# Layer 0 inverse deviation on GpSimd: tensor-scalar steps rewritten as tensor-tensor with constant tiles, and the GpSimd start-up block extended

A Trainium2 kernel in raw Bass, reviewed for correctness before it was run.

## The reference

~~~python
import numpy as np
import jax
import jax.numpy as jnp
def _softmax(x, axis=-1):
    return jax.nn.softmax(x, axis=axis)
def _gelu(x):
    return jax.nn.gelu(x, approximate=True)
def _silu(x):
    return jax.nn.silu(x)
def _sigmoid(x):
    return jax.nn.sigmoid(x)
def _layernorm(x, axis=-1, eps=1e-5):
    m = jnp.mean(x, axis=axis, keepdims=True)
    v = jnp.var(x, axis=axis, keepdims=True)
    return (x - m) / jnp.sqrt(v + eps)
def _scatter_add(tgt, idx, src, axis=0):
    return tgt.at[idx].add(src)
def _segment_sum(src, seg, n):
    return jax.ops.segment_sum(src, seg, n)
kernel_name = 'mk_adj_resnorm_d2_adj_256_8a5bd3'
def setup_inputs(seed: int = 0):
    np.random.seed(seed)
    _w = jnp.asarray
    def _rec_inputs():
        import jax
        import jax.numpy as jnp
        _gk = jax.random.key(seed)
        x = -0.0005207 + 1.001 * jax.random.normal(jax.random.fold_in(_gk, 1), (8, 2048, 256), jnp.float32)
        _a = jax.random.bernoulli(jax.random.fold_in(_gk, 2), 0.0078125, (2048, 2048))
        _a = jnp.logical_or(_a, jnp.swapaxes(_a, -1, -2))
        _a = jnp.logical_or(_a, jnp.eye(2048, dtype=bool))
        adj = _a.astype(jnp.int32)
        return x, adj
    x, adj = _rec_inputs()
    def _L0_gnn_setup():
        import jax, jax.numpy as jnp
        import numpy as np
        import math
        CHUNK = 256
        NUM_HEADS = 4
        EPS = 1e-05
        key = jax.random.key(seed)
        ks = jax.random.split(key, 12)
        B, N, F = (4, 2048, 256)
        x = jax.random.normal(ks[0], (B, N, F), dtype=jnp.float32)
        adj_matrix = jax.random.randint(ks[1], (N, N), 0, 2, dtype=jnp.int32)
        s = 1.0 / math.sqrt(F)
        Wq = jax.random.normal(ks[2], (F, F), dtype=jnp.float32) * s
        bq = jnp.zeros((F,), dtype=jnp.float32)
        Wk = jax.random.normal(ks[3], (F, F), dtype=jnp.float32) * s
        bk = jnp.zeros((F,), dtype=jnp.float32)
        Wv = jax.random.normal(ks[4], (F, F), dtype=jnp.float32) * s
        bv = jnp.zeros((F,), dtype=jnp.float32)
        Wo = jax.random.normal(ks[5], (F, F), dtype=jnp.float32) * s
        bo = jnp.zeros((F,), dtype=jnp.float32)
        gamma = jnp.ones((F,), dtype=jnp.float32)
        beta = jnp.zeros((F,), dtype=jnp.float32)
        return {'x': x, 'adj_matrix': adj_matrix, 'Wq': Wq, 'bq': bq, 'Wk': Wk, 'bk': bk, 'Wv': Wv, 'bv': bv, 'Wo': Wo, 'bo': bo, 'gamma': gamma, 'beta': beta}
    _L0_gnn_all = _L0_gnn_setup()
    _L0_gnn_in = {k: v for k, v in _L0_gnn_all.items() if k in ('Wq', 'bq', 'Wk', 'bk', 'Wv', 'bv', 'Wo', 'bo', 'gamma', 'beta', )}
    del _L0_gnn_all
    def _L1_gnn_setup():
        import jax, jax.numpy as jnp
        import numpy as np
        LEAKY_ALPHA = 0.2
        key = jax.random.key(seed)
        k1, k2, k3, k4 = jax.random.split(key, 4)
        B, N, Fin, Fout = (8, 2048, 256, 256)
        h = jax.random.normal(k1, (B, N, Fin), dtype=jnp.float32)
        adj = jax.random.randint(k2, (N, N), 0, 2, dtype=jnp.int32)
        W = jax.random.normal(k3, (Fin, Fout), dtype=jnp.float32) * (1.414 * (6.0 / (Fin + Fout)) ** 0.5)
        a = jax.random.normal(k4, (2 * Fout, 1), dtype=jnp.float32) * (1.414 * (6.0 / (2 * Fout + 1)) ** 0.5)
        return {'h': h, 'adj': adj, 'W': W, 'a': a}
    _L1_gnn_all = _L1_gnn_setup()
    _L1_gnn_in = {k: v for k, v in _L1_gnn_all.items() if k in ('W', 'a', )}
    del _L1_gnn_all
    return {
        "x": x,
        "adj": adj,
        "L0_gnn_Wq": _L0_gnn_in["Wq"],
        "L0_gnn_bq": _L0_gnn_in["bq"],
        "L0_gnn_Wk": _L0_gnn_in["Wk"],
        "L0_gnn_bk": _L0_gnn_in["bk"],
        "L0_gnn_Wv": _L0_gnn_in["Wv"],
        "L0_gnn_bv": _L0_gnn_in["bv"],
        "L0_gnn_Wo": _L0_gnn_in["Wo"],
        "L0_gnn_bo": _L0_gnn_in["bo"],
        "L0_gnn_gamma": _L0_gnn_in["gamma"],
        "L0_gnn_beta": _L0_gnn_in["beta"],
        "L1_gnn_W": _L1_gnn_in["W"],
        "L1_gnn_a": _L1_gnn_in["a"],
    }
def reference(x, adj, L0_gnn_Wq, L0_gnn_bq, L0_gnn_Wk, L0_gnn_bk, L0_gnn_Wv, L0_gnn_bv, L0_gnn_Wo, L0_gnn_bo, L0_gnn_gamma, L0_gnn_beta, L1_gnn_W, L1_gnn_a):
    import jax
    import jax.numpy as jnp
    def _L0_gnn_ref(x, adj_matrix, Wq, bq, Wk, bk, Wv, bv, Wo, bo, gamma, beta):
        import jax, jax.numpy as jnp
        import numpy as np
        import math
        CHUNK = 256
        NUM_HEADS = 4
        EPS = 1e-05
        B, N, Fin = x.shape
        H = NUM_HEADS
        Dout = Wq.shape[0]
        Dh = Dout // H
        Nc = N // CHUNK
        q = (x @ Wq.T + bq).reshape(B, N, H, Dh).transpose(0, 2, 1, 3)
        k = (x @ Wk.T + bk).reshape(B, N, H, Dh).transpose(0, 2, 1, 3)
        v = (x @ Wv.T + bv).reshape(B, N, H, Dh).transpose(0, 2, 1, 3)
        kc = k.reshape(B, H, Nc, CHUNK, Dh)
        vc = v.reshape(B, H, Nc, CHUNK, Dh)
        scores = jnp.einsum('bhnd,bhjcd->bhnjc', q, kc) / jnp.sqrt(jnp.asarray(Dh, dtype=q.dtype))
        scores = jnp.clip(scores, -10.0, 10.0)
        mask = adj_matrix.reshape(N, Nc, CHUNK)[None, None]
        scores = jnp.where(mask == 0, jnp.asarray(-10.0, scores.dtype), scores)
        attn = jax.nn.softmax(scores, axis=-1)
        ctx = jnp.einsum('bhnjc,bhjcd->bhnd', attn, vc)
        ctx = ctx.transpose(0, 2, 1, 3).reshape(B, N, Dout)
        out = ctx @ Wo.T + bo
        out = out + x
        mu = jnp.mean(out, axis=-1, keepdims=True)
        var = jnp.mean(jnp.square(out - mu), axis=-1, keepdims=True)
        out = (out - mu) * jax.lax.rsqrt(var + EPS) * gamma + beta
        return out
    def _L1_gnn_ref(h, adj, W, a):
        import jax, jax.numpy as jnp
        import numpy as np
        LEAKY_ALPHA = 0.2
        Fout = W.shape[1]
        Wh = jnp.einsum('bnf,fo->bno', h, W)
        a1 = a[:Fout, 0]
        a2 = a[Fout:, 0]
        s_i = Wh @ a1
        s_j = Wh @ a2
        e = jax.nn.leaky_relu(s_i[:, :, None] + s_j[:, None, :], negative_slope=LEAKY_ALPHA)
        N = Wh.shape[1]
        mask = (adj > 0) | jnp.eye(N, dtype=bool)
        e = jnp.where(mask[None, :, :], e, -jnp.inf)
        attention = jax.nn.softmax(e, axis=-1)
        attention = jnp.nan_to_num(attention, nan=0.0)
        h_prime = jnp.einsum('bij,bjo->bio', attention, Wh)
        return jax.nn.elu(h_prime)
    x = _layernorm(x + _L0_gnn_ref(x, adj, L0_gnn_Wq, L0_gnn_bq, L0_gnn_Wk, L0_gnn_bk, L0_gnn_Wv, L0_gnn_bv, L0_gnn_Wo, L0_gnn_bo, L0_gnn_gamma, L0_gnn_beta), axis=-1)
    x = _layernorm(x + _L1_gnn_ref(x, adj, L1_gnn_W, L1_gnn_a), axis=-1)
    return x
_drawn_inputs = setup_inputs
def setup_inputs(seed=0):
    import zlib
    import numpy as np
    out = dict(_drawn_inputs(seed))
    spreads = {'L0_gnn_bq': (0.0, 0.1),
     'L0_gnn_bk': (0.0, 2.0),
     'L0_gnn_bv': (0.0, 0.1),
     'L0_gnn_bo': (0.0, 0.1),
     'L0_gnn_gamma': (1.0, 0.2),
     'L0_gnn_beta': (0.0, 0.1)}
    factors = {}
    for name, (base, spread) in spreads.items():
        noise = np.random.default_rng([zlib.crc32(name.encode()), seed]).standard_normal(out[name].shape)
        drawn = base * np.exp(spread * noise) if base else spread * noise
        out[name] = jnp.asarray(drawn.astype(out[name].dtype))
    for name, factor in factors.items():
        out[name] = (out[name] * factor).astype(out[name].dtype)
    return out
~~~

## The kernel before

This version passed the check below.

Parts that the change does not touch are left out, as marked.

~~~python
from contextlib import ExitStack
import concourse.bass as bass
from concourse import mybir
ALU = mybir.AluOpType
ACT = mybir.ActivationFunctionType
F32 = mybir.dt.float32
BF16 = mybir.dt.bfloat16
I32 = mybir.dt.int32
I8 = mybir.dt.int8
P = 128
HEADS = 4
CLIP = 10.0
EPS = 1e-5
ALPHA = 0.2
BIG = 1.0e38
CW = 512
RING = 4
SEG = 256
def layer0(nc, x, xT, adjT, wqT, wkT, wvT, woT, bq, bk, bv, bo, gamma, beta, x1):
    B, N, F = x.shape
    KB = F // P
    DH = F // HEADS
    PAIRS = HEADS // 2
    JB = N // P
    NC = N // CW
    T = CW // P
    STEPS = NC * JB
    HALF = P // 2
    QUAD = P // HEADS
    HALVES = DH // QUAD
    LIM = CLIP * DH ** 0.5
    SJ = SEG // P
    SEGS = STEPS // SJ
    CSEGS = JB // SJ
    CTX_LAG, DEN_LAG, NORM_LAG = 3, 3, 5
    VU = JB // 2
    assert SJ == 2 and NC == 4 and JB == 16 and B >= 2 and HALVES == 2 and T == 4
    uses = {0: ("k", 2, 0), 1: ("k", 2, 1), 2: ("k", 3, 0), 3: ("k", 3, 1), 4: ("v", 4),
            9: ("v", 5), 10: ("v", 6), 11: ("v", 7), 12: ("q", 1, 0), 14: ("q", 1, 1),
            JB + 10: ("q", 2, 0), JB + 12: ("q", 2, 1), 2 * JB + 1: ("q", 3, 0), 2 * JB + 2: ("q", 3, 1)}
    LAST_Q = 2 * JB + 2
    uses.update({JB * c + 5 + t: ("o", t) for c in range(NC) for t in range(T)})
    NEXT = {48: ("q", 0, 0), 49: ("q", 0, 1), 52: ("k", 0, 0), 57: ("k", 0, 1), 58: ("k", 1, 0), 59: ("k", 1, 1),
            60: ("v", 0), 61: ("v", 1), 62: ("v", 2), 63: ("v", 3)}
    assert not set(uses) & set(NEXT)
    order = sorted([*uses, *NEXT])
    PRJ = len(order)
    FIRST = len(NEXT)
    LAST = B * PRJ
    def count(b, per, n=0):
        i, s = b
        return i * per + (s * per + n)
    def batch_of(d, b):
        return d[b[0] + b[1]] if b[1] else d[b[0]]
    def following(b):
        return b[0], b[1] + 1
    def back(b, n, per):
        return (b, n) if n >= 0 else ((b[0], b[1] - 1), n + per)
    def use_number(b, n, more):
        skipped = 0 if more else sum(other < n for other in NEXT)
        return count(b, PRJ, FIRST + order.index(n) - skipped)
    def use_at(b, n, more):
        if n in uses:
            return b, uses[n]
        return (following(b), NEXT[n]) if more and n in NEXT else None
    def run(engine, prologue, chunk, tail):
        prologue()
        for c in range(2):
            chunk((0, 0), c, c, True)
        with engine.Fori(0, B - 1) as i:
            for s, c in ((0, 2), (0, 3), (1, 0), (1, 1)):
                chunk((i, s), c, 2, True)
        for c in (2, 3):
            chunk((B - 1, 0), c, 2, False)
        tail((B - 1, 0))
    with ExitStack() as ctx:
        def sb(name, shape, dt=F32):
            return ctx.enter_context(nc.sbuf_tensor(name, shape, dt))
        def sem(name):
            return ctx.enter_context(nc.semaphore(name))
        clip_hi = sb("clip_hi", [P, JB, N], I8)
        x_cols = sb("x_cols", [P, KB, N])
        k_cols = sb("k_cols", [P, PAIRS, N])
        v_rows = sb("v_rows", [P, JB, F])
        q_cols = sb("q_cols", [P, 2, PAIRS, CW])
        probs = sb("probs", [P, RING, HEADS, CW])
        psums = sb("psums", [P, 2, HEADS, CW])
        inv_den = sb("inv_den", [P, 2, CW])
        seg_ctx = sb("seg_ctx", [P, 2, HALVES, CW])
        ctx_t = sb("ctx_t", [P, 2, HALVES, CW])
        x_rows = sb("x_rows", [P, 2, T, F])
        res = sb("res", [P, 2, T, F])
        wq = sb("wq", [P, KB, F])
        wk = sb("wk", [P, KB, F])
        wv = sb("wv", [P, KB, F])
        wo = sb("wo", [P, KB, F])
        bq_c = sb("bq_c", [P, PAIRS])
        bk_c = sb("bk_c", [P, PAIRS])
        bv_c = sb("bv_c", [P, HALVES])
        bv_w = sb("bv_w", [P, HALVES, P])
        bo_r = sb("bo_r", [P, F])
        gamma_r = sb("gamma_r", [P, F])
        beta_r = sb("beta_r", [P, F])
        ones = sb("ones", [P, QUAD])
        bn = sb("bn", [P, 2, T, 6])
        mv = sb("mv", [P, 2, T, 2])
        var_eps = sb("var_eps", [P, 2, T])
        tick = sb("tick", [P, 1])
        minus_half = sb("minus_half", [P, T])
        rstd = sb("rstd", [P, 2, T])
        less_mean = sb("less_mean", [P, 2, T])
        nmr = sb("nmr", [P, 2, T])
        sc_ps = ctx.enter_context(nc.psum_tensor("sc_ps", [P, PAIRS, 2, CW], F32))
        ctx_ps = ctx.enter_context(nc.psum_tensor("ctx_ps", [P, HALVES, CW], F32))
        den_ps = ctx.enter_context(nc.psum_tensor("den_ps", [P, CW], F32))
        prj_ps = ctx.enter_context(nc.psum_tensor("prj_ps", [P, CW], F32))
        s_w = sem("weights_loaded")
        s_bo = sem("bo_with_bv")
        s_adj = [sem(f"adj_loaded{i}") for i in range(4)]
        s_flag = sem("adj_flagged")
        s_ones = sem("ones_set")
        s_xT = sem("x_cols_loaded")
        s_x = [sem("x_rows_loaded0"), sem("x_rows_loaded1")]
        s_xfree = sem("x_rows_used")
        s_fill = sem("slot_filled")
        s_read = sem("slot_read")
        s_k = sem("k_ready")
        s_v = sem("v_ready")
        s_prj = sem("prj_filled")
        s_prjfree = sem("prj_read")
        s_q = sem("q_ready")
        s_exp = sem("probs_ready")
        s_pv = sem("context_added")
        s_pool = sem("segment_summed")
        s_den = sem("den_ready")
        s_ln = sem("den_logged")
        s_inv = sem("den_inverted")
        s_norm = sem("segment_normed")
        s_acc = sem("segment_added")
        s_xb = sem("x_plus_bo")
        s_xbeta = sem("x_plus_beta")
        s_bn = [sem("stats_1"), sem("stats_2")]
        s_ag = [sem("mean_var_1"), sem("mean_var_2")]
        s_ve = [sem("var_eps_1"), sem("var_eps_2")]
        s_pw = [sem("rstd_1"), sem("rstd_2")]
        s_rs = [sem("nmr_1"), sem("nmr_2")]
        s_n = [sem("normed_1"), sem("normed_2")]
        s_gam = sem("times_gamma")
        s_z = sem("plus_x")
        s_x1 = [sem("x1_stored0"), sem("x1_stored1")]
        def head_rows(hh):
            return slice(HALF * hh, HALF * hh + HALF)
        def quad(h):
            return slice(QUAD * h, QUAD * h + QUAD)
        stage = probs[:, :, :, :].rearrange("p s h i -> p s (h i)").bitcast(I32)
        adj_v = adjT.rearrange("(q a p) (c i) -> c q p a i", p=P, a=4, i=CW)
        block = ctx.enter_context(nc.Block())
        @block.sync
        def _(sp):
            for w, d in ((wk, wkT), (wv, wvT), (wq, wqT), (wo, woT)):
                sp.dma_start(w[:, :, :], d.rearrange("(k p) o -> p k o", p=P)).then_inc(s_w, 16)
            sp.dma_start(x_cols[:, :, :], xT[0].rearrange("(k p) n -> p k n", p=P)).then_inc(s_xT, 16)
            for i in range(NC * 4):
                if i >= 4:
                    sp.wait_ge(s_flag, 2 * (i - 3))
                sp.dma_start(stage[:, i % 4, :].rearrange("p (a i) -> p a i", a=4),
                             adj_v[i // 4, i % 4]).then_inc(s_adj[i % 4], 16)
            def load_rows(b, c):
                sp.wait_ge(s_xfree, count(b, NC, c + 1))
                sp.dma_start(x_rows[:, c % 2, :, :], batch_of(x, b)[c * CW:(c + 1) * CW, :]
                             .rearrange("(t p) f -> p t f", p=P)).then_inc(s_x[c % 2], 16)
            def store_x1(b, c):
                sp.wait_ge(s_n[1], count(b, NC * T, (c + 1) * T))
                sp.dma_start(batch_of(x1, b)[c * CW:(c + 1) * CW, :].rearrange("(t p) f -> p t f", p=P),
                             res[:, c % 2, :, :]).then_inc(s_x1[c % 2], 16)
            def chunk(b, c, prev, more):
                if prev == 2:
                    store_x1(*back(b, c - 2, NC))
                load_rows(b, c)
                if c == 2 and more:
                    sp.wait_ge(s_prj, use_number(b, LAST_Q, more) + 1)
                    sp.dma_start(x_cols[:, :, :], batch_of(xT, following(b))
                                 .rearrange("(k p) n -> p k n", p=P)).then_inc(s_xT, 16)
            def tail(b):
                store_x1(b, NC - 2)
                store_x1(b, NC - 1)
                for s in s_x1:
                    sp.wait_ge(s, 16 + 16 * B * NC // 2)
            run(sp, lambda: None, chunk, tail)
        @block.gpsimd
        def _(pool):
            pool.memset(ones[:, :], 1.0).then_inc(s_ones, 1)
            pool.memset(minus_half[:, :], -0.5).then_inc(s_ones, 1)
            pool.wait_ge(s_ones, 2)
            pool.sem_inc(s_acc, 2)
            for s in s_rs:
                pool.sem_inc(s, 1)
            pool.sem_inc(s_pool, RING)
            def inverse_deviation(b, c, which):
                pool.wait_ge(s_ag[which], count(b, NC * T, T * (c + 1)))
                pool.tensor_scalar(var_eps[:, which, :], mv[:, which, :, 1], EPS, None, ALU.add)\
                    .then_inc(s_ve[which], 1)
                pool.wait_ge(s_ve[which], count(b, NC, c + 1))
                pool.tensor_tensor(rstd[:, which, :], var_eps[:, which, :], minus_half[:, :], ALU.pow)\
                    .then_inc(s_pw[which], 1)
                pool.tensor_scalar(less_mean[:, which, :], mv[:, which, :, 0], -1.0, None, ALU.mult)\
                    .then_inc(s_pw[which], 1)
                pool.wait_ge(s_pw[which], count(b, 2 * NC, 2 * (c + 1)))
                pool.tensor_tensor(nmr[:, which, :], less_mean[:, which, :], rstd[:, which, :], ALU.mult)\
                    .then_inc(s_rs[which], 1)
            def sum_segment(b, q):
                pool.wait_ge(s_den, count(b, SEGS, q + 1))
                for p in range(PAIRS):
                    pair = slice(2 * p, 2 * p + 2)
                    pool.wait_ge(s_exp, count(b, PAIRS * STEPS, PAIRS * (SJ * q + 1) + p + 1))
                    pool.tensor_tensor(psums[:, q % 2, pair, :], probs[:, (SJ * q) % RING, pair, :],
                                       probs[:, (SJ * q + 1) % RING, pair, :], ALU.add).then_inc(s_pool, 1)
            def add_segment(b, q):
                c, k = divmod(q, CSEGS)
                pool.wait_ge(s_norm, count(b, SEGS, 2 + q + 1))
                pool.wait_ge(s_acc, count(b, SEGS, 2 + q))
                if k == 0:
                    pool.sem_inc(s_acc, 1)
                    return
                pool.tensor_tensor(ctx_t[:, c % 2, :, :], ctx_t[:, c % 2, :, :], seg_ctx[:, q % 2, :, :],
                                   ALU.add).then_inc(s_acc, 1)
            def chunk(b, c, prev, more):
                for k in range(CSEGS):
                    q = c * CSEGS + k
                    if prev or q >= 2:
                        add_segment(*back(b, q - 2, SEGS))
                    sum_segment(b, q)
                    if k == 4 and prev:
                        inverse_deviation(*back(b, c - 1, NC), 0)
                    if k == 1 and prev == 2:
                        inverse_deviation(*back(b, c - 2, NC), 1)
            def tail(b):
                inverse_deviation(b, NC - 2, 1)
                for q in range(SEGS - 2, SEGS):
                    add_segment(b, q)
                inverse_deviation(b, NC - 1, 0)
                inverse_deviation(b, NC - 1, 1)
            run(pool, lambda: None, chunk, tail)
        @block.scalar
        def _(act):
            for t, d in ((bo_r, bo), (gamma_r, gamma), (beta_r, beta)):
                act.dma_start(t[:, :], d.partition_broadcast(P)).then_inc(s_w, 16)
            with nc.allow_non_contiguous_dma(reason="256 biases, once"):
                act.dma_start(bq_c[:, :], bq.rearrange("(k p) -> p k", p=P)).then_inc(s_w, 16)
                act.dma_start(bk_c[:, :], bk.rearrange("(k p) -> p k", p=P)).then_inc(s_w, 16)
                act.dma_start(bv_c[:, :], bv.rearrange("(z p) -> p z", p=P)).then_inc(s_w, 16)
            act.preload_act_table_set("natural_log_exp_and_others")
            act.wait_ge(s_w, 160)
            def take_k(b, c, p):
                act.activation(k_cols[:, p, c * CW:(c + 1) * CW], prj_ps[:, :], ACT.Identity,
                               bias=bk_c[:, p:p + 1]).then_inc(s_k, 1)
                act.wait_ge(s_k, count(b, PAIRS * NC, PAIRS * c + p + 1))
                act.sem_inc(s_prjfree, 1)
            def take_q(b, c, p):
                act.activation(q_cols[:, c % 2, p, :], prj_ps[:, :], ACT.Identity,
                               bias=bq_c[:, p:p + 1]).then_inc(s_q, 1)
                act.wait_ge(s_q, count(b, PAIRS * NC, PAIRS * c + p + 1))
                act.sem_inc(s_prjfree, 1)
            def take_v(b, g):
                act.activation(v_rows[:, 2 * g:2 * g + 2, :], prj_ps[:, :].rearrange("p (t f) -> p t f", f=F),
                               ACT.Copy).then_inc(s_v, 1)
                act.wait_ge(s_v, count(b, VU, g + 1))
                act.sem_inc(s_prjfree, 1)
            def take(of, use, number):
                kind, *which = use
                if kind in "kqv":
                    act.wait_ge(s_prj, number + 1)
                if kind == "v":
                    take_v(of, *which)
                if kind == "k":
                    take_k(of, *which)
                if kind == "q":
                    take_q(of, *which)
            def norm(b, c, t, which):
                if t == 0:
                    act.wait_ge(s_rs[which], count(b, NC, 1 + c + 1))
                    if which == 1:
                        act.wait_ge(s_z, count(b, 2 * NC, 2 * c + 2))
                act.activation(res[:, c % 2, t, :], res[:, c % 2, t, :], ACT.Identity,
                               scale=rstd[:, which, t:t + 1], bias=nmr[:, which, t:t + 1])\
                   .then_inc(s_n[which], 1)
            def invert(b, q):
                act.wait_ge(s_den, count(b, SEGS, 2 + q + 1))
                act.wait_ge(s_norm, count(b, SEGS, q + 1))
                act.activation(inv_den[:, q % 2, :], den_ps[:, :], ACT.Ln).then_inc(s_ln, 1)
                act.wait_ge(s_ln, count(b, SEGS, 1 + q + 1))
                act.activation(inv_den[:, q % 2, :], inv_den[:, q % 2, :], ACT.Exp, scale=-1.0)\
                   .then_inc(s_inv, 1)
            def prologue():
                for u, n in enumerate(NEXT):
                    take((0, 0), NEXT[n], u)
            def chunk(b, c, prev, more):
                for j in range(JB):
                    n = c * JB + j
                    for p in range(PAIRS):
                        pair = slice(2 * p, 2 * p + 2)
                        act.wait_ge(s_read, count(b, PAIRS * STEPS, 2 + PAIRS * n + p + 1))
                        act.activation(probs[:, n % RING, pair, :], probs[:, n % RING, pair, :], ACT.Exp,
                                       scale=DH ** -0.5).then_inc(s_exp, 1)
                        at = PAIRS * j + p
                        if prev and at in (23, 24, 25, 26):
                            norm(*back(b, c - 1, NC), at - 23, 0)
                        if prev == 2 and at in (9, 10, 11, 12):
                            norm(*back(b, c - 2, NC), at - 9, 1)
                    used = use_at(b, n, more)
                    if used:
                        take(*used, use_number(b, n, more))
                    if n % SJ == 1 and (prev or n >= DEN_LAG):
                        at, m = back(b, n - DEN_LAG, STEPS)
                        invert(at, m // SJ)
            def tail(b):
                invert(b, SEGS - 1)
                for t in range(T):
                    norm(b, NC - 2, t, 1)
                for which in range(2):
                    for t in range(T):
                        norm(b, NC - 1, t, which)
            run(act, prologue, chunk, tail)
        @block.tensor
        def _(pe):
            pe.sem_inc(s_pv, RING)
            pe.sem_inc(s_den, 2)
            pe.sem_inc(s_ln, 1)
            pe.wait_ge(s_w, 160)
            pe.wait_ge(s_ones, 1)
            def project(b, use, number):
                kind, *which = use
                pe.wait_ge(s_prjfree, number + 1)
                if kind == "k":
                    c, p = which
                    for k in range(KB):
                        last = pe.matmul(prj_ps[:, :], wk[:, k, p * P:(p + 1) * P],
                                         x_cols[:, k, c * CW:(c + 1) * CW], start=(k == 0), stop=(k == KB - 1))
                if kind == "q":
                    c, p = which
                    for k in range(KB):
                        last = pe.matmul(prj_ps[:, :], wq[:, k, p * P:(p + 1) * P],
                                         x_cols[:, k, c * CW:(c + 1) * CW], start=(k == 0), stop=(k == KB - 1))
                if kind == "v":
                    g, = which
                    for t in range(2):
# ... lines 347 to 350 left out
                if kind == "o":
                    (at, c), t = b, which[0]
                    if t == 0:
                        pe.wait_ge(s_acc, count(at, SEGS, 2 + CSEGS * (c + 1)))
                    for z in range(HALVES):
                        last = pe.matmul(prj_ps[:, 0:F], ctx_t[:, c % 2, z, t * P:(t + 1) * P], wo[:, z, :],
# ... lines 357 to 391 left out
            def prologue():
# ... lines 393 to 398 left out
                for u, n in enumerate(NEXT):
                    project(None, NEXT[n], u)
                pe.wait_ge(s_bo, HALVES + 2)
            def chunk(b, c, prev, more):
                for j in range(JB):
# ... lines 404 to 406 left out
                    if used:
# ... lines 408 to 414 left out
                        elif use[1] == 0:
                            pe.wait_ge(s_prjfree, use_number(b, n, more) + 1)
                            pe.sem_inc(s_prj, T)
                    if n % SJ == 1 and (prev or n >= DEN_LAG):
                        at, m = back(b, n - DEN_LAG, STEPS)
# ... lines 420 to 431 left out
        def _(dve):
            dve.sem_inc(s_read, 2)
            dve.sem_inc(s_prjfree, 1)
            dve.sem_inc(s_norm, 2)
            dve.sem_inc(s_xfree, 2)
            for s in s_x1:
                dve.sem_inc(s, 16)
            def bias_with_bv():
                dve.wait_ge(s_ones, 1)
                for z in range(HALVES):
                    dve.tensor_scalar(bv_w[:, z, :].rearrange("p (g m) -> p g m", g=P // QUAD),
                                      ones[:, None, :].broadcast_to([P, P // QUAD, QUAD]),
                                      bv_c[:, z:z + 1], float(CSEGS), ALU.mult, ALU.mult).then_inc(s_bo, 1)
                dve.wait_ge(s_bo, HALVES + 1)
                dve.tensor_tensor(bo_r[:, :], den_ps[:, 0:F], bo_r[:, :], ALU.add).then_inc(s_bo, 1)
            def normalise(b, q):
                c, k = divmod(q, CSEGS)
# ... lines 449 to 452 left out
                else:
                    dve.wait_ge(s_acc, count(b, SEGS, q + 1))
                    to = seg_ctx[:, q % 2, :, :]
                dve.tensor_tensor(to, ctx_ps[:, :, :], inv_den[:, q % 2, :][:, None, :].broadcast_to([P, HALVES, CW]),
                                  ALU.mult).then_inc(s_norm, 1)
            def add_bo(b, c, half):
                two = slice(2 * half, 2 * half + 2)
# ... lines 460 to 462 left out
                dve.tensor_tensor(res[:, c % 2, two, :], x_rows[:, c % 2, two, :],
                                  bo_r[:, None, :].broadcast_to([P, 2, F]), ALU.add).then_inc(s_xb, 1)
            def add_beta(b, c, half):
                two = slice(2 * half, 2 * half + 2)
                dve.wait_ge(s_xb, count(b, 2 * NC, 2 * c + 2))
                dve.tensor_tensor(x_rows[:, c % 2, two, :], x_rows[:, c % 2, two, :],
                                  beta_r[:, None, :].broadcast_to([P, 2, F]), ALU.add).then_inc(s_xbeta, 1)
            def add_projection(b, c, t, number):
                dve.wait_ge(s_prj, number + 1)
                dve.wait_ge(s_xb, count(b, 2 * NC, 2 * c + 2))
                dve.tensor_tensor(res[:, c % 2, t, :], prj_ps[:, 0:F], res[:, c % 2, t, :], ALU.add)\
                   .then_inc(s_prjfree, 1)
                dve.wait_ge(s_prjfree, 1 + number + 1)
# ... lines 476 to 479 left out
            def variance(b, c, which):
# ... lines 481 to 483 left out
                for t in range(T):
                    dve.bn_aggr(mv[:, which, t, :], bn[:, which, t, :]).then_inc(s_ag[which], 1)
            def times_gamma(b, c, half):
                two = slice(2 * half, 2 * half + 2)
                dve.wait_ge(s_n[0], count(b, NC * T, T * c + 2 * (half + 1)))
                dve.tensor_tensor(res[:, c % 2, two, :], res[:, c % 2, two, :],
                                  gamma_r[:, None, :].broadcast_to([P, 2, F]), ALU.mult).then_inc(s_gam, 1)
            def add_x(b, c, half):
                two = slice(2 * half, 2 * half + 2)
                dve.wait_ge(s_gam, count(b, 2 * NC, 2 * c + 1 + half))
                dve.wait_ge(s_xbeta, count(b, 2 * NC, 2 * c + 1 + half))
                dve.tensor_tensor(res[:, c % 2, two, :], res[:, c % 2, two, :],
                                  x_rows[:, c % 2, two, :], ALU.add).then_inc(s_z, 1)
                if half == 1:
                    dve.wait_ge(s_z, count(b, 2 * NC, 2 * c + 2))
                    dve.sem_inc(s_xfree, 1)
            def clip_piece(i):
                c, q = divmod(i, 4)
                dve.wait_ge(s_adj[i % 4], 16 * (i // 4 + 1))
                piece = stage[:, i % 4, :]
                dve.tensor_scalar(piece, piece, 0, int(2 * LIM), ALU.not_equal, ALU.mult).then_inc(s_flag, 1)
                dve.wait_ge(s_flag, 2 * i + 1)
                dve.tensor_scalar(clip_hi[:, 4 * q:4 * q + 4, c * CW:(c + 1) * CW],
                                  piece.rearrange("p (a i) -> p a i", a=4), -LIM, None, ALU.add)\
                   .then_inc(s_flag, 1)
            def prologue():
# ... lines 510 to 514 left out
            def clip(b, n, p):
# ... lines 516 to 522 left out
                dve.scalar_tensor_tensor(
                    out=probs[:, n % RING, pair, :], in0=sc_ps[:, p, :, :], scalar=-LIM,
                    in1=clip_hi[:, j, c * CW:(c + 1) * CW][:, None, :].broadcast_to([P, 2, CW]),
                    op0=ALU.max, op1=ALU.min).then_inc(s_read, 1)
            def chunk(b, c, prev, more):
                before = back(b, c - 1, NC)
                for j in range(JB):
# ... lines 530 to 551 left out
                    if used:
# ... lines 553 to 555 left out
                        if kind == "o" and not prev and which[0] == T - 1:
                            dve.wait_ge(s_prj, use_number(b, n, more) + 1)
                            dve.sem_inc(s_prjfree, T)
            def tail(b):
                c = NC - 1
# ... lines 561 to 580 left out
def layer1(nc, x1, adjT, W, a, out):
    B, N, F = x1.shape
    KB = F // P
    JB = N // P
    NC = N // CW
    T = CW // P
    STEPS = NC * JB
    ERING = 8
    AHEAD = 3
    OUT_BANKS = 6
    TU, WU, SU = KB * NC, JB, NC
    USES = TU + WU + SU
    uses_at = [1 + u for u in range(TU)] + [10 + 27 * j // JB for j in range(JB)] \
        + [37 + 2 * c for c in range(NC)]
    TAKEN = 4
# ... lines 596 to 599 left out
    LATE = 3
    ON_POOL = (5, 8, 10, 12, 13)
    ON_DVE = [j for j in range(JB) if j not in ON_POOL]
    def max_at(j):
        return 17 + 27 * j // JB
    ROWS_AT = (53, 55, 57, 59)
# ... lines 606 to 627 left out
    with ExitStack() as ctx:
        def sb(name, shape, dt=F32):
            return ctx.enter_context(nc.sbuf_tensor(name, shape, dt))
        def sem(name):
            return ctx.enter_context(nc.semaphore(name))
# ... lines 633 to 652 left out
        bn = sb("bn1", [P, T, 6])
        mv = sb("mv1", [P, T, 2])
        var_eps = sb("var_eps1", [P, T])
        tick = sb("tick1", [P, 1])
        pool_tick = sb("pool_tick", [P, 1])
# ... lines 658 to 665 left out
        prep_ps = ctx.enter_context(nc.psum_tensor("prep_ps", [P, 2, CW], F32))
        out_ps = ctx.enter_context(nc.psum_tensor("out_ps", [P, OUT_BANKS, CW], F32))
# ... lines 668 to 748 left out
        def _(pool):
# ... lines 750 to 756 left out
            def reduce(b):
                p = b[1] % 2
                pool.wait_ge(s_best, count(b, JB, JB))
                pool.tensor_tensor(pool_tick[:, :], minus_half[:, 0:1], minus_half[:, 1:2], ALU.add)
                pool.partition_all_reduce(low[:, p, :], best[:, p, :], P, bass.bass_isa.ReduceOp.max)\
                    .then_inc(s_all, 1)
            def add_mask(b, c, j):
                n = c * JB + j
                tile = e[:, n % ERING, :]
                pool.wait_ge(s_max, count(b, STEPS, n + 1))
                pool.tensor_tensor(tile, tile, mask[:, j, c * CW:(c + 1) * CW], ALU.add).then_inc(s_logp, 1)
            def less_one(b, c):
                pool.wait_ge(s_xr[c % 2], count(b, 16 * (NC // 2), 16 * (c // 2 + 1)))
                pool.tensor_tensor(x_res[:, c % 2, :, :], x_res[:, c % 2, :, :],
                                   one[:, :, None].broadcast_to([P, T, F]), ALU.subtract).then_inc(s_x1r, 1)
            def residual(b, c):
                pool.wait_ge(s_elu, count(b, NC, c + 1))
                pool.wait_ge(s_x1r, count(b, NC, c + 1))
                pool.tensor_tensor(h[:, c % 2, :, :], h[:, c % 2, :, :], x_res[:, c % 2, :, :], ALU.add)\
                    .then_inc(s_r, 1)
            def inverse_deviation(b, c):
                pool.wait_ge(s_ve, count(b, NC, c + 1))
                pool.tensor_tensor(rstd[:, :], var_eps[:, :], minus_half[:, :], ALU.pow).then_inc(s_pw, 1)
            def prologue():
                for j in range(JB):
# ... lines 782 to 806 left out
        BANK_ORDER = (2, 3, 0, 1)
        @block.scalar
        def _(act):
            act.sem_inc(s_prepread, 2)
            act.preload_act_table_set("exp_and_others")
            act.wait_ge(s_w, 48)
# ... lines 813 to 887 left out
        def _(pe):
            pe.sem_inc(s_mm, ERING)
            pe.wait_ge(s_id, 5)
            pe.wait_ge(s_wa, 2 * KB + KB)
# ... lines 892 to 919 left out
            def steps(b, chunks, prev, more):
                p = b[1] % 2
                for c in chunks:
                    for j, ts in order:
# ... lines 924 to 936 left out
                        if T - 1 in ts:
                            last.then_inc(s_mm, 1)
                            for u in uses_in(n) if more else ():
                                prepare(following(b), u)
            run(pe, steps, prologue, lambda b: None)
        @block.vector
        def _(dve):
            dve.sem_inc(s_h, 2 * T)
            for s in s_st:
                dve.sem_inc(s, 16)
            dve.wait_ge(s_w, 48)
            for k in range(KB):
                for i, (row, dst) in enumerate(((a1_r, wa1[:, k:k + 1]), (a2_r, w_ext[:, k, 0:1]))):
                    dve.tensor_tensor_reduce(out=trash[:, 2 * k + i, :], in0=w_ext[:, k, 1:F + 1], in1=row[:, :],
                                             scale=1.0, scalar=0.0, op0=ALU.mult, op1=ALU.add,
                                             accum_out=dst).then_inc(s_wa, 1)
            dve.wait_ge(s_wa, 2 * KB)
            dve.wait_ge(s_id, 1)
            for k in range(KB):
                dve.tensor_scalar(wa1_b[:, k, :], a1_r[:, 0:P], 0.0, wa1[:, k:k + 1], ALU.mult, ALU.add)\
                   .then_inc(s_wa, 1)
            def mask_piece(i):
                q, c = divmod(i, NC)
                dve.wait_ge(s_adj[i % 4], 16 * (i // 4 + 1))
                dve.tensor_scalar(mask[:, 4 * q:4 * q + 4, c * CW:(c + 1) * CW],
                                  stages[i % 4].rearrange("p (a i) -> p a i", a=4),
                                  0, -BIG, ALU.is_le, ALU.mult).then_inc(s_mask, 1)
            def fifths(b):
                p = b[1] % 2
                dve.wait_ge(s_prepread, count(b, USES, 2 + TU + WU))
                dve.tensor_scalar(s_fifth[:, p, :], wh[:, p, :, 0], ALPHA, None, ALU.mult)\
                   .then_inc(s_fifths, 1)
            def maximum(b, j):
                p = b[1] % 2
                dve.wait_ge(s_prepread, count(b, USES, 2 + TU + j + 1))
                if j == 0:
                    dve.tensor_scalar(best[:, p, :], mask[:, 0, :], wh[:, p, 0, 0:1], None, ALU.add)\
                       .then_inc(s_best, 1)
                else:
                    dve.wait_ge(s_best, count(b, JB, j))
                    dve.scalar_tensor_tensor(out=best[:, p, :], in0=mask[:, j, :], scalar=wh[:, p, j, 0:1],
                                             in1=best[:, p, :], op0=ALU.add, op1=ALU.max).then_inc(s_best, 1)
            def row_operation(b, k):
                p = b[1] % 2
                if k == 0:
                    dve.wait_ge(s_prepread, count(b, USES, 2 + USES))
                    dve.wait_ge(s_all, count(b, 1, 1))
                    dve.tensor_tensor(low[:, p, :], low[:, p, :], s_row[:, :], ALU.add).then_inc(s_rows, 1)
                if k == 1:
                    dve.wait_ge(s_rows, count(b, 4, 1))
                    dve.scalar_tensor_tensor(out=low[:, p, :], in0=low[:, p, :], scalar=ALPHA, in1=low[:, p, :],
                                             op0=ALU.mult, op1=ALU.max).then_inc(s_rows, 1)
                if k == 2:
                    dve.wait_ge(s_rows, count(b, 4, 2))
                    dve.tensor_tensor(best[:, p, :], s_row[:, :], low[:, p, :], ALU.subtract).then_inc(s_rows, 1)
                if k == 3:
                    dve.scalar_tensor_tensor(out=low[:, p, :], in0=s_row[:, :], scalar=ALPHA, in1=low[:, p, :],
                                             op0=ALU.mult, op1=ALU.subtract).then_inc(s_rows, 1)
            def invert(b, c):
                dve.wait_ge(s_mm, count(b, STEPS, ERING + (c + 1) * JB))
                for t in BANK_ORDER:
                    dve.reciprocal(rden[:, c % 2, t:t + 1], out_ps[:, bank(c, t), F:F + 1]).then_inc(s_rd, 1)
            def elu(b, c):
                dve.wait_ge(s_en, count(b, NC, c + 1))
                dve.scalar_tensor_tensor(out=h[:, c % 2, :, :], in0=h[:, c % 2, :, :], scalar=0.0,
                                         in1=neg[:, :, :], op0=ALU.max, op1=ALU.add).then_inc(s_elu, 1)
            def stats(b, c, t):
                dve.wait_ge(s_r, count(b, NC, c + 1))
                dve.bn_stats(bn[:, t, :], h[:, c % 2, t, :]).then_inc(s_bn, 1)
            def variance(b, c):
                dve.wait_ge(s_bn, count(b, NC * T, T * (c + 1)))
                dve.memset(tick[:, :], 0.0)
                for t in range(T):
                    dve.bn_aggr(mv[:, t, :], bn[:, t, :]).then_inc(s_ag, 1)
                dve.wait_ge(s_ag, count(b, NC * T, T * (c + 1)))
                dve.tensor_scalar(var_eps[:, :], mv[:, :, 1], EPS, None, ALU.add).then_inc(s_ve, 1)
            def offset(b, c):
                dve.wait_ge(s_pw, count(b, NC, c + 1))
                dve.scalar_tensor_tensor(out=nmr[:, :], in0=mv[:, :, 0], scalar=-1.0, in1=rstd[:, :],
                                         op0=ALU.mult, op1=ALU.mult).then_inc(s_rs, 1)
            def prologue():
                for i in range(NC * 4):
# ... lines 1019 to 1030 left out
            def larger_side(b, n):
# ... lines 1032 to 1037 left out
                dve.scalar_tensor_tensor(out=tile, in0=best[:, p, c * CW:(c + 1) * CW],
                                         scalar=wh[:, p, j, 0:1], in1=tile, op0=ALU.add, op1=ALU.max)\
                   .then_inc(s_max, 1)
            def steps(b, chunks, prev, more):
                for c in chunks:
                    before = chunk_before(b, c)
                    for j in range(JB):
# ... lines 1045 to 1050 left out
                        if j in ON_DVE:
                            dve.wait_ge(s_max, count(b, STEPS, n + 1))
                            dve.tensor_tensor(tile, tile, mask[:, j, c * CW:(c + 1) * CW], ALU.add)\
                               .then_inc(s_log, 1)
                        if prev and j == 2:
# ... lines 1056 to 1082 left out
def build(nc, x, xT, adjT, wqT, wkT, wvT, woT, bq, bk, bv, bo, gamma, beta, W, a, out):
    x1 = nc.dram_tensor("x1", tuple(x.shape), F32, kind="Internal").ap()
    layer0(nc, x, xT, adjT, wqT, wkT, wvT, woT, bq, bk, bv, bo, gamma, beta, x1)
    layer1(nc, x1, adjT, W, a, out)
def kernel(x, adj, L0_gnn_Wq, L0_gnn_bq, L0_gnn_Wk, L0_gnn_bk, L0_gnn_Wv, L0_gnn_bv, L0_gnn_Wo, L0_gnn_bo,
# ... lines 1088 to 1102 left out
    args = [nc.dram_tensor(f"in_{name}", v.shape, mybir.dt.from_np(v.dtype), kind="ExternalInput").ap()
            for name, v in arrays.items()]
    out = nc.dram_tensor("out_0", x.shape, F32, kind="ExternalOutput").ap()
# ... lines 1106 to 1109 left out
~~~

## The change

The small GpSimd operations that turn a LayerNorm variance and mean into `rstd` and `nmr` are rewritten so that every one of them is a `tensor_tensor`. Two constant tiles, `eps_t` and `zeros`, are filled once at start-up. They replace the immediate `EPS` in the variance add and the multiplication by -1.0 that negates the mean. The start-up wait on `s_ones` grows from 2 to 4 to cover the two new memsets.

~~~diff
--- before.py
+++ after.py
@@ -108,8 +108,10 @@
         tick = sb("tick", [P, 1])
         minus_half = sb("minus_half", [P, T])
         rstd = sb("rstd", [P, 2, T])
         less_mean = sb("less_mean", [P, 2, T])
+        eps_t = sb("eps_t", [P, T])
+        zeros = sb("zeros", [P, T])
         nmr = sb("nmr", [P, 2, T])
         sc_ps = ctx.enter_context(nc.psum_tensor("sc_ps", [P, PAIRS, 2, CW], F32))
         ctx_ps = ctx.enter_context(nc.psum_tensor("ctx_ps", [P, HALVES, CW], F32))
         den_ps = ctx.enter_context(nc.psum_tensor("den_ps", [P, CW], F32))
@@ -190,21 +192,24 @@
         @block.gpsimd
         def _(pool):
             pool.memset(ones[:, :], 1.0).then_inc(s_ones, 1)
             pool.memset(minus_half[:, :], -0.5).then_inc(s_ones, 1)
-            pool.wait_ge(s_ones, 2)
+            pool.memset(eps_t[:, :], EPS).then_inc(s_ones, 1)
+            pool.memset(zeros[:, :], 0.0).then_inc(s_ones, 1)
+            pool.wait_ge(s_ones, 4)
+            pool.sem_inc(s_acc, 2)
             pool.sem_inc(s_acc, 2)
             for s in s_rs:
                 pool.sem_inc(s, 1)
             pool.sem_inc(s_pool, RING)
             def inverse_deviation(b, c, which):
                 pool.wait_ge(s_ag[which], count(b, NC * T, T * (c + 1)))
-                pool.tensor_scalar(var_eps[:, which, :], mv[:, which, :, 1], EPS, None, ALU.add)\
+                pool.tensor_tensor(var_eps[:, which, :], mv[:, which, :, 1], eps_t[:, :], ALU.add)\
                     .then_inc(s_ve[which], 1)
                 pool.wait_ge(s_ve[which], count(b, NC, c + 1))
                 pool.tensor_tensor(rstd[:, which, :], var_eps[:, which, :], minus_half[:, :], ALU.pow)\
                     .then_inc(s_pw[which], 1)
-                pool.tensor_scalar(less_mean[:, which, :], mv[:, which, :, 0], -1.0, None, ALU.mult)\
+                pool.tensor_tensor(less_mean[:, which, :], zeros[:, :], mv[:, which, :, 0], ALU.subtract)\
                     .then_inc(s_pw[which], 1)
                 pool.wait_ge(s_pw[which], count(b, 2 * NC, 2 * (c + 1)))
                 pool.tensor_tensor(nmr[:, which, :], less_mean[:, which, :], rstd[:, which, :], ALU.mult)\
                     .then_inc(s_rs[which], 1)
~~~

## The check

The check is the build for the chip, then a run in the instruction-level simulator with its race detector on. The run must end, and the outputs must be finite and agree with the reference within bounds. The ways it can end:

A. it passes
B. a data race: two accesses to the same memory (SBUF, PSUM or DRAM) that nothing orders, a PSUM bank conflict among them
C. a semaphore race: a wait that different increments can meet, or an increment or clear that is not ordered with a wait and can change what the wait sees
D. deadlock or hang: instructions wait on each other for ever, whether the build finds the cycle, the simulator stops, or the run times out
E. NaN or inf turns up in an output or on the way
F. wrong values: finite, but they differ from the reference by more than the check allows
G. a read of memory that was never written or still holds another tile's data, or an access out of bounds
H. the build refuses the kernel: no space, an operand or instruction that the hardware rules do not allow, or a check of the builder such as low-precision accumulation
I. the chip stops the program with an error

## The review, before the run

**Constant tiles: safe.** `eps_t` and `zeros` are written only by GpSimd memsets and read only by GpSimd. `pool.wait_ge(s_ones, 4)` covers all four memsets before any reader. The tensor and vector engines still wait for `s_ones` at 1, which the first memset, of `ones`, meets. The earlier version already had more increments than those waits needed.

**Shapes and numerics: safe.** `mv[:, which, :, 1]`, `eps_t` and `var_eps[:, which, :]` are all [128, 4] fp32. `zeros - mean` equals `-1.0 * mean`. `subtract` and `add` in `tensor_tensor` on GpSimd are used elsewhere in the file.

**Counts inside `inverse_deviation`: safe.** `s_ve` still gets one increment per call, `s_pw` two and `s_rs` one.

**Space: safe.** Layer 0 holds about 185 KiB per partition and the two tiles add 32 bytes. The SBUF page of the Trainium skill gives about 208 KiB usable.

**`s_acc`: not safe.** After the change the start-up block contains `pool.sem_inc(s_acc, 2)` twice, so the semaphore starts at 4. Every wait still assumes 2. After m segments are added the value is 4 + m, so each wait passes two segments early. Extra increments cannot block anything, so there is no deadlock. What matters is what each wait used to protect.

1. `add_segment` waits `count(b, SEGS, 2 + q)` before `ctx_t += seg_ctx`. This orders the read of `ctx_t` after the previous segment's write.
   - For q = 2 the wait is for 4. It used to need the `sem_inc` of segment 0 and the completion of add 1. Now the start-up value meets it.
   - The other wait is `s_norm` for segment 2. It leads back through `den_ps` to `sum_segment(2)`, which GpSimd issues before add 1, so it says nothing about add 1.
   - `sum_segment(3)` lies between the two adds but waits only on `s_den` and `s_exp`.
   - Add 2 therefore reads and rewrites `ctx_t[:, 0]` with no semaphore after add 1. The code waits for same-engine dependencies elsewhere, for example on `s_ve` and `s_pw`, so program order alone is evidently not relied on.

2. The output projection waits `count(at, SEGS, 2 + CSEGS * (c + 1))` before reading `ctx_t` as the stationary operand.
   - For chunk 0 that is 10. It used to mean all eight segments; now 4 + 6 = 10 passes with adds 6 and 7 outstanding.
   - At step 21 the tensor engine has consumed `sum_segment(8)`, queued after add 6, so add 6 may be covered by GpSimd order.
   - Add 7 is queued just before `sum_segment(9)`, whose denominator matmul comes after this projection in step 21. The visible code gives no other path from add 7 to the projection. This is a cross-engine write against a read.

3. `normalise` waits `count(b, SEGS, q + 1)` before overwriting `seg_ctx[:, q % 2]`, which add q-2 reads.
   - The direct ordering is gone.
   - A path probably survives: add q-2 precedes `sum_segment(q)` on GpSimd, which feeds den(q), then inv(q), then this write.

**Order of increments.** At k = 0, `pool.sem_inc(s_acc, 1)` was held behind the completed previous add. With the looser wait it can overtake the increment of add 7, so a semaphore race is also possible. That comes in chunk 1, while the unordered `ctx_t` accesses begin at segment 2 of chunk 0.

**Values.** Real timing may still put the adds before their readers, since the schedule leaves several steps of slack. Plausible numbers would not satisfy a race detector that checks ordering.

**Least trust:** the doubled `pool.sem_inc(s_acc, 2)` and the `ctx_t` accesses that depended on the old starting value.

Chances: A 5%, B 82%, C 9%, D 1%, E 0%, F 2%, G 0.5%, H 0.5%, I 0%.

Forecast: B

## The result

The version failed with a data race.

~~~text
RaceCondition: Single-core race (core 0)
READ(ctx_t) without proper synchronization with prior op WRITE(ctx_t) which is Pool instruction #16, but this READ is only synchronized with Pool instructions through #15.
Prior Instruction I-210 :  PL TensorTensor wait:S[segment_added]>=3 out=[dt.float32@ctx_t_set:[[2048, 128], [1, 1024]]] in=[dt.float32@ctx_t_set:[[2048, 128], [1, 1024]], dt.float32@seg_ctx_set+1024:[[2048, 128], [1, 1024]]] op=AluOpType.add  update:S[segment_added]++1
Current Instruction I-218 :  PL TensorTensor wait:S[segment_added]>=4 out=[dt.float32@ctx_t_set:[[2048, 128], [1, 1024]]] in=[dt.float32@ctx_t_set:[[2048, 128], [1, 1024]], dt.float32@seg_ctx_set:[[2048, 128], [1, 1024]]] op=AluOpType.add  update:S[segment_added]++1
~~~

## The repair

A later version passed the same check. Against the failing version:

~~~diff
--- before.py
+++ after.py
@@ -190,19 +190,18 @@
                     sp.wait_ge(s, 16 + 16 * B * NC // 2)
             run(sp, lambda: None, chunk, tail)
         @block.gpsimd
         def _(pool):
             pool.memset(ones[:, :], 1.0).then_inc(s_ones, 1)
             pool.memset(minus_half[:, :], -0.5).then_inc(s_ones, 1)
             pool.memset(eps_t[:, :], EPS).then_inc(s_ones, 1)
             pool.memset(zeros[:, :], 0.0).then_inc(s_ones, 1)
             pool.wait_ge(s_ones, 4)
-            pool.sem_inc(s_acc, 2)
             pool.sem_inc(s_acc, 2)
             for s in s_rs:
                 pool.sem_inc(s, 1)
             pool.sem_inc(s_pool, RING)
             def inverse_deviation(b, c, which):
                 pool.wait_ge(s_ag[which], count(b, NC * T, T * (c + 1)))
                 pool.tensor_tensor(var_eps[:, which, :], mv[:, which, :, 1], eps_t[:, :], ALU.add)\
                     .then_inc(s_ve[which], 1)
                 pool.wait_ge(s_ve[which], count(b, NC, c + 1))
~~~

## Why

The fault is the second `pool.sem_inc(s_acc, 2)` in the GpSimd start-up block. The change left the existing line in place and added a copy above it. The counter `s_acc` therefore starts at 4, while every wait on it is still written for a start of 2.

`add_segment(b, q)` guards its accumulate with `pool.wait_ge(s_acc, count(b, SEGS, 2 + q))`. In the first batch the batch part of `count` is zero, so the wait is for 2 + q. The increments arrive one per segment: a bare `sem_inc` for segment 0, and the completion of the `tensor_tensor` for each later segment of the chunk.

| | start 2 (before) | start 4 (after) |
|---|---|---|
| after segment 0 | 3 | 5 |
| after add 1 completes | 4 | 6 |
| add 2 waits for | 4 | 4 |

With a start of 2, the value 4 can only be reached once add 1 has completed. With a start of 4, the value 4 is present before any segment is added, so the wait says nothing about add 1.

The tool's two instructions match this pair.

- The prior one waits for `S[segment_added]>=3`, which is q = 1, and reads `seg_ctx_set+1024`, the slot `q % 2 == 1`.
- The current one waits for `S[segment_added]>=4`, which is q = 2, and reads the first slot of `seg_ctx`.
- Both read and write `ctx_t` at the same offset, which is `c % 2 == 0`.

In code order GpSimd issues `sum_segment(2)`, add 1, `sum_segment(3)`, add 2. Add 2 also waits on `s_norm` for segment 2. That chain leads back to the segment sums of segment 2, which were issued before add 1.

The message says that the read is "only synchronized with Pool instructions through #15" while the write is #16. This agrees with a chain that ends just before add 1, although the message does not name #15.

`sum_segment(3)` adds no ordering either. Its waits are on `s_den` and `s_exp`, and neither is raised by add 1.

The repair deletes one of the two `sem_inc` lines and nothing else. The start value is 2 again, so each wait again requires the same segments as before the change; for add 2 that is the completion of add 1. That restores the missing dependency rather than hiding it from the checker, and the repaired version passed the same check.

The rest of the change is still in the passing version: `eps_t`, `zeros`, the two extra memsets, `pool.wait_ge(s_ones, 4)` and the two `tensor_tensor` rewrites. None of these lines has anything to do with the failure.

The extra 2 also loosened other waits on the same semaphore. The output projection's `pe.wait_ge(s_acc, count(at, SEGS, 2 + CSEGS * (c + 1)))` waits for 10 in chunk 0, and 4 + 6 reaches that with adds 6 and 7 outstanding. The wait in `normalise` before `seg_ctx` is rewritten is loosened by the same two segments.

The run stopped at its first report, so whether the tool would also have flagged these is not run. The output values of the faulty version are also not shown.

## On a chip

The reported pair may do no harm on a chip: the Trainium skill's GPSIMD Engine Reference has each core serve the same 16 partitions of every instruction and warns of stale reads when a different core wrote the bytes, and here each core rereads only partitions it wrote itself. The output projection is a different matter, because by the code the tensor engine's wait no longer covers the last two adds into `ctx_t`, so it could read an incomplete sum if those adds ran late. No chip run is shown.

## The review in hindsight

The review was right, and named the very pair that the tool reported. The step that decided it was to set the new start value of 4 against the unchanged wait: "For q = 2 the wait is for 4 ... Now the start-up value meets it."

It then closed the alternative paths. It followed `s_norm` back to `sum_segment(2)`, which precedes add 1, and noted that `sum_segment(3)` waits only on `s_den` and `s_exp`. That left no semaphore between the two accumulates.

For this pair it also treated program order on GpSimd as no protection, from the file's own habit of waiting on `s_ve` and `s_pw` between dependent GpSimd operations. The report confirmed that the detector takes the same view. Deadlock was rightly set aside, since extra increments cannot hold a `wait_ge` back.

The cross-engine read by the projection, which the review worked out as a second conflict, was neither confirmed nor refuted by this run.

## What to carry to other kernels

A semaphore's start-up increment is part of every wait on it: when a prologue is edited, add up the initial value again and compare it with the constant in each `wait_ge`. A surplus makes waits pass early, here by two segments, and does not itself hold a `wait_ge` back, so look for a race before a hang. For each loosened wait, ask which completion it used to prove and whether another chain of semaphores still proves it. Two dependent operations on one engine can need that proof too, since the race detector here did not accept program order on GpSimd.
